# A change to a kernel

A Trainium2 kernel in Tile for eight cores. Each change is traced through the code before it is run; then its result is given, and at the end why.

## The inputs

From the reference program:

~~~python
kernel_name = 'mk_seq_preln_d1_jaxref_r2_1cf509'
_drawn_inputs = setup_float32
def setup_float32(seed: int=0):
    np.random.seed(seed)
    _w = jnp.asarray
    def _L0_attn_setup():
        import jax, jax.numpy as jnp
        import numpy as np
        key = jax.random.key(0)
        ks = jax.random.split(key, 5)
        B, S, D = (2, 1024, 512)
        scale = 0.02
        return {'x': jax.random.normal(ks[0], (B, S, D), dtype=jnp.float32), 'q_proj_weight': jax.random.normal(ks[1], (D, D), dtype=jnp.float32) * scale, 'k_proj_weight': jax.random.normal(ks[2], (D, D), dtype=jnp.float32) * scale, 'v_proj_weight': jax.random.normal(ks[3], (D, D), dtype=jnp.float32) * scale, 'o_proj_weight': jax.random.normal(ks[4], (D, D), dtype=jnp.float32) * scale}
    _L0_attn_in = _L0_attn_setup()
    def _L0_ffn_setup():
        import jax, jax.numpy as jnp
        import numpy as np
        FP8_MAX = 448.0
        def quant_fp8(x):
            amax = jnp.max(jnp.abs(x)).astype(jnp.float32)
            scale = jnp.minimum(FP8_MAX / jnp.maximum(amax, 1e-12), FP8_MAX)
            x_fp8 = jnp.clip(x * scale, -FP8_MAX, FP8_MAX).astype(jnp.float8_e4m3fn)
            return (x_fp8, 1.0 / scale)
        key = jax.random.key(0)
        k1, k2, k3 = jax.random.split(key, 3)
        B, S, IN, OUT = (4, 4096, 512, 512)
        input = jax.random.normal(k1, (B, S, IN), dtype=jnp.float32)
        bound = 1.0 / np.sqrt(IN)
        weight = jax.random.uniform(k2, (OUT, IN), dtype=jnp.float32, minval=-bound, maxval=bound)
        bias = jax.random.uniform(k3, (OUT,), dtype=jnp.float32, minval=-bound, maxval=bound)
        return {'input': input, 'weight': weight, 'bias': bias}
    _L0_ffn_in = _L0_ffn_setup()
    _d = {'L0_attn_x': _L0_attn_in['x'], 'L0_attn_q_proj_weight': _L0_attn_in['q_proj_weight'], 'L0_attn_k_proj_weight': _L0_attn_in['k_proj_weight'], 'L0_attn_v_proj_weight': _L0_attn_in['v_proj_weight'], 'L0_attn_o_proj_weight': _L0_attn_in['o_proj_weight'], 'L0_ffn_weight': _L0_ffn_in['weight'], 'L0_ffn_bias': _L0_ffn_in['bias']}
    _x0 = _d['L0_attn_x']
    _d['L0_attn_x'] = jax.random.normal(jax.random.fold_in(jax.random.key(0), 1), (8, 1024, 512), dtype=_x0.dtype)
    del _x0
    return _d
def setup_float32(seed=0):
    import zlib
    import numpy as np
    out = dict(_drawn_inputs(seed))
    spreads = {}
    factors = {'L0_attn_q_proj_weight': 8.0,
     'L0_attn_k_proj_weight': 8.0,
     'L0_attn_v_proj_weight': 2.849,
     'L0_attn_o_proj_weight': 2.816,
     'L0_ffn_bias': 4.124}
    for name, (base, spread) in spreads.items():
        noise = np.random.default_rng([zlib.crc32(name.encode()), seed]).standard_normal(out[name].shape)
        drawn = base * np.exp(spread * noise) if base else spread * noise
        out[name] = jnp.asarray(drawn.astype(out[name].dtype))
    for name, factor in factors.items():
        out[name] = (out[name] * factor).astype(out[name].dtype)
    return out
def setup_inputs():
    return {k: jnp.asarray(v).astype(jnp.bfloat16) for k, v in setup_float32(0).items()}
~~~

## The kernel

This version passes the check below.

~~~python
import functools
from contextlib import ExitStack
import ml_dtypes
import numpy as np
import concourse.bass as bass
from concourse import mybir
from concourse.libnrt import (
    PhysicalAddress,
    get_dma_mask_from_physical,
    logical_to_physical_core_id,
)
F32 = mybir.dt.float32
BF16 = mybir.dt.bfloat16
U16 = mybir.dt.uint16
ALU = mybir.AluOpType
ACTF = mybir.ActivationFunctionType
AX = mybir.AxisListType
GROUPS = [list(range(8))]
NODE = 128
HEADS = 16
HD = 32
SCALE = float(HD) ** -0.5
OFFSET = 65.0 / SCALE
def input_shard_spec():
    return {"L0_attn_x": (("core_a", "core_b", "hbm"), None, None)}
@functools.cache
def _route(node_id_4, phys):
    phys_of = [logical_to_physical_core_id(lg, node_id_4, trn_type="TRN2") for lg in range(NODE)]
    lg = phys_of.index(phys)
    root = phys_of[lg - lg % 8]
    return lg % 8, root, get_dma_mask_from_physical(phys, root)
def kernel(tc, ins, outs):
    nc = tc.nc
    x_d = ins["L0_attn_x"]
    w_d = {
        "q": ins["L0_attn_q_proj_weight"],
        "k": ins["L0_attn_k_proj_weight"],
        "v": ins["L0_attn_v_proj_weight"],
        "o": ins["L0_attn_o_proj_weight"],
        "f": ins["L0_ffn_weight"],
    }
    b_d = ins["L0_ffn_bias"]
    out = outs[0]
    with (
        tc.tile_pool(name="const", bufs=1) as const,
        tc.tile_pool(name="big", bufs=1) as big,
        tc.tile_pool(name="work", bufs=3) as work,
        tc.tile_pool(name="ptile", bufs=12) as ptile,
        tc.tile_pool(name="ps", bufs=5, space=bass.MemoryType.PSUM) as ps,
        tc.tile_pool(name="pbg", bufs=2, space=bass.MemoryType.PSUM) as pbg,
        tc.tile_pool(name="pav", bufs=1, space=bass.MemoryType.PSUM) as pav,
        ExitStack() as early_stack,
    ):
        early = early_stack.enter_context(tc.tile_pool(name="early", bufs=1))
        def inline(arr, name):
            d = nc.inline_tensor(arr.astype(ml_dtypes.bfloat16), name=f"{name}_c")
            t = const.tile([128, 128], BF16, name=name)
            return t, d
        low = np.tril(np.ones((128, 128), bool))
        ident, ident_d = inline(np.eye(128), "ident")
        tri, tri_d = inline(np.where(low, 0.0, -1e30), "tri")
        triT, triT_d = inline(np.where(low.T, 0.0, -1e30), "triT")
        identf_d = nc.inline_tensor(np.eye(128, dtype=np.float32), name="identf_c")
        identf = const.tile([128, 128], F32, name="identf")
        biasb = const.tile([128, 512], BF16, name="biasb")
        xs = early.tile([128, 8, 512], BF16, name="xs")
        x_r = x_d[0].rearrange("(t p) d -> p t d", p=128)
        wn = {nm: early.tile([128, 4, 512], BF16, name=f"wn_{nm}") for nm in "qkvof"}
        def load_w(nm):
            nc.sync.dma_start(out=wn[nm][:], in_=w_d[nm].rearrange("(c p) d -> p c d", p=128))
        for t in range(4):
            nc.sync.dma_start(out=xs[:, t], in_=x_r[:, t])
        nc.sync.dma_start(out=ident[:], in_=ident_d[:])
        load_w("q")
        load_w("k")
        nc.sync.dma_start(out=tri[:], in_=tri_d[:])
        nc.sync.dma_start(out=triT[:], in_=triT_d[:])
        load_w("v")
        nc.sync.dma_start(out=xs[:, 4:8], in_=x_r[:, 4:8])
        load_w("o")
        load_w("f")
        nc.sync.dma_start(out=identf[:], in_=identf_d[:])
        nc.sync.dma_start(out=biasb[:], in_=b_d[:].partition_broadcast(128))
        ones = const.tile([128, 128], BF16, name="ones")
        nc.vector.memset(ones[:], 1.0)
        onesf = const.tile([1, 128], F32, name="onesf")
        nc.vector.memset(onesf[:], 1.0)
        eps = const.tile([128, 1], F32, name="eps")
        nc.vector.memset(eps[:], 1e-5)
        nc.scalar.preload_act_table_set("natural_log_exp_and_others")
        xnT = early.tile([128, 4, 1024], BF16, name="xnT")
        wT = {nm: (big if nm == "f" else early).tile([128, 4, 512], BF16, name=f"wT_{nm}") for nm in "qkvof"}
        qT = early.tile([128, 4, 1024], BF16, name="qT")
        kT = early.tile([128, 4, 1024], BF16, name="kT")
        va = early.tile([128, 8, HEADS, 34], BF16, name="va")
        nc.vector.memset(va[:, :, :, 32:33], 1.0)
        x2 = big.tile([128, 8, 512], F32, name="x2")
        hT = big.tile([128, 4, 1024], BF16, name="hT")
        amax = const.tile([128, 8], F32, name="amax")
        nmq = [const.tile([128, 4, 4, 32], BF16, name=f"nmq{i}") for i in range(2)]
        for i in range(2):
            nc.vector.memset(nmq[i][:], 0.0)
        flip = [0]
        def copy(out_ap, in_ap, eng=None):
            if eng is None:
                flip[0] ^= 1
                eng = "v" if flip[0] else "s"
            if eng == "v":
                nc.vector.tensor_copy(out=out_ap, in_=in_ap)
            else:
                nc.scalar.copy(out=out_ap, in_=in_ap)
        def bg_f32(name):
            return pbg.tile([128, 512], F32, name=name, tag="bg")
        def bg_b16(name):
            return pbg.tile([128, 8, 128], BF16, name=name, tag="bg")
        def stats(src):
            st = work.tile([128, 6], F32, name="st")
            nc.vector.bn_stats(out=st[:], in_=src)
            mv = work.tile([128, 2], F32, name="mv")
            nc.vector.bn_aggr(out=mv[:], in_=st[:])
            ln = work.tile([128, 1], F32, name="ln")
            nc.scalar.activation(ln[:], mv[:, 1:2], ACTF.Ln, bias=eps[:])
            rs = work.tile([128, 1], F32, name="rs")
            nc.scalar.activation(rs[:], ln[:], ACTF.Exp, scale=-0.5)
            return mv, rs
        def layernorm(dst, src):
            mv, rs = stats(src)
            nc.vector.tensor_scalar(
                out=dst, in0=src, scalar1=mv[:, 0:1], scalar2=rs[:], op0=ALU.subtract, op1=ALU.mult
            )
        def transpose_w(nm, src, half, eng):
            p = bg_b16("pw")
            for j in range(8):
                dc, kc = 2 * half + j // 4, j % 4
                nc.tensor.transpose(p[:, j], src[:, kc, dc * 128 : (dc + 1) * 128], ident[:])
            copy(wT[nm][:, 2 * half : 2 * half + 2].rearrange("p a (c k) -> p (a c) k", c=4), p[:], eng)
        def xn_tile(t, eng):
            xn = work.tile([128, 512], BF16, name="xn")
            layernorm(xn[:], xs[:, t])
            p = bg_b16("px")
            for dc in range(4):
                nc.tensor.transpose(p[:, dc], xn[:, dc * 128 : (dc + 1) * 128], ident[:])
            copy(xnT[:, :, t * 128 : (t + 1) * 128], p[:, 0:4], eng)
        def proj_qk(nm, g, c, eng):
            p = bg_f32("pqk")
            for dc in range(4):
                nc.tensor.matmul(
                    p[:],
                    wT[nm][:, dc, g * 128 : (g + 1) * 128],
                    xnT[:, dc, c * 512 : (c + 1) * 512],
                    start=dc == 0,
                    stop=dc == 3,
                )
            copy((qT if nm == "q" else kT)[:, g, c * 512 : (c + 1) * 512], p[:], eng)
        def proj_v(t, eng):
            p = bg_f32("pv")
            for dc in range(4):
                nc.tensor.matmul(
                    p[:], xnT[:, dc, t * 128 : (t + 1) * 128], wT["v"][:, dc], start=dc == 0, stop=dc == 3
                )
            copy(va[:, t, :, 0:32], p[:].rearrange("p (h e) -> p h e", h=HEADS), eng)
        negs = {}
        NS = 64
        kd = []
        for g in range(4):
            kd.append(early.tile([128, 4, 128], BF16, name=f"kd{g}"))
            nc.gpsimd.memset(kd[g][:], 0.0)
        def spread_k(g):
            for j in range(4):
                r = 32 * j
                nc.gpsimd.tensor_copy(out=kd[g][r : r + 32, j], in_=kT[r : r + 32, g, 0:128])
        def standin_max(g, c):
            nm = nmq[g % 2]
            for half in range(2):
                p = bg_f32("pst")
                for i in range(2):
                    q0 = c * 512 + (2 * half + i) * 128
                    nc.tensor.matmul(
                        p[:, 4 * i * NS : 4 * (i + 1) * NS],
                        qT[:, g, q0 : q0 + 128],
                        kd[g][:, :, 0:NS],
                        start=i == 0,
                        stop=i == 1,
                        skip_group_check=True,
                    )
                mx = work.tile([128, 2, 4], F32, name="mx")
                nc.vector.tensor_reduce(
                    out=mx[:], in_=p[:].rearrange("p (b h k) -> p b h k", h=4, b=2), axis=AX.X, op=ALU.max
                )
                lo = 1 if c == 0 and half == 0 else 0
                nc.vector.tensor_scalar(
                    out=nm[:, 2 * half + lo : 2 * half + 2, :, 0],
                    in0=mx[:, lo:2],
                    scalar1=-1.0,
                    scalar2=-OFFSET,
                    op0=ALU.mult,
                    op1=ALU.add,
                )
        def standin_first(g):
            nm = nmq[g % 2]
            p = bg_f32("pst")
            nc.tensor.matmul(p[:], qT[:, g, 0:128], kd[g][:].rearrange("p h k -> p (h k)"), start=True, stop=True)
            p3 = p[:].rearrange("p (h k) -> p h k", h=4)
            nc.vector.tensor_tensor(
                out=p3, in0=p3, in1=tri[:].unsqueeze(1).to_broadcast([128, 4, 128]), op=ALU.add
            )
            mx = work.tile([128, 4], F32, name="mx0")
            nc.vector.tensor_reduce(out=mx[:], in_=p3, axis=AX.X, op=ALU.max)
            nc.vector.tensor_scalar(out=nm[:, 0, :, 0], in0=mx[:], scalar1=-1.0, scalar2=None, op0=ALU.mult)
        def standin_t(g, c, eng):
            nm = nmq[g % 2]
            pt = bg_b16("ptn")
            for qb in range(4):
                nc.tensor.transpose(pt[:, qb], nm[:, qb].rearrange("p h e -> p (h e)"), ident[:])
            negT = work.tile([128, 512], BF16, name="negT")
            copy(negT[:], pt[:, 0:4].rearrange("p a b -> p (a b)"), eng)
            negs[(g, c)] = negT
        avs = {}
        attn_cs = {}
        rinv = const.tile([128, 4, 4, 8], F32, name="rinv")
        def scores(g, c, kp):
            negT = negs[(g, c // 2)]
            n0 = (c % 2) * 256
            diag = kp == c
            w = 384 if diag else 512
            sp = [ps.tile([128, 512], F32, name="s", tag="s") for j in range(4)]
            for i in range(2):
                lo = 128 if diag and i else 0
                for j in range(4):
                    r = 32 * j
                    nc.tensor.matmul(
                        sp[j][:, 256 * i : 256 * (i + 1) - lo],
                        kT[r : r + 32, g, (2 * kp + i) * 128 : (2 * kp + i + 1) * 128],
                        qT[r : r + 32, g, c * 256 + lo : (c + 1) * 256],
                        start=i == 0,
                        stop=False,
                        skip_group_check=True,
                    )
            if diag:
                for i in range(2):
                    for j in range(4):
                        r = 32 * j
                        nc.tensor.matmul(
                            sp[j][:, 256 * i : 256 + 128 * i],
                            ones[r : r + 32, :],
                            negT[r : r + 32, n0 + 128 * i : n0 + 256],
                            start=False,
                            stop=False,
                            skip_group_check=True,
                        )
                for j in range(4):
                    nc.tensor.matmul(
                        sp[j][:].rearrange("p (a b) -> p a b", a=2)[:, :, 0:128],
                        ident[:],
                        triT[:].unsqueeze(1).to_broadcast([128, 2, 128]),
                        start=False,
                        stop=True,
                        skip_group_check=True,
                    )
            else:
                for j in range(4):
                    r = 32 * j
                    nc.tensor.matmul(
                        sp[j][:].rearrange("p (a b) -> p a b", a=2),
                        ones[r : r + 32, :],
                        negT[r : r + 32, n0 : n0 + 256].unsqueeze(1).to_broadcast([32, 2, 256]),
                        start=False,
                        stop=True,
                        skip_group_check=True,
                    )
            pts = []
            for j in range(4):
                pt = ptile.tile([128, 512], BF16, name="pt")
                nc.scalar.activation(pt[:, 0:w], sp[j][:, 0:w], ACTF.Exp, scale=SCALE)
                pts.append(pt)
            return pts
        def av(g, c, kp, pts):
            diag = kp == c
            if kp == 0:
                avs[(g, c)] = pav.tile([128, 2, 4, 33], F32, name="av")
            acc = avs[(g, c)]
            for j in range(4):
                for i in range(2):
                    for qb in range(2):
                        if diag and i and not qb:
                            continue
                        o = 256 if diag and i else 256 * i + 128 * qb
                        nc.tensor.matmul(
                            acc[:, qb, j],
                            pts[j][:, o : o + 128],
                            va[:, 2 * kp + i, 4 * g + j, 0:33],
                            start=kp == 0 and j == 0 and i == 0 and qb == 0,
                            stop=diag and j == 3 and i == 1,
                            skip_group_check=True,
                        )
            if not diag:
                return
            rl = rinv[:, c, g].rearrange("p (b h) -> p b h", b=2)
            nc.vector.reciprocal(out=rl, in_=acc[:, :, :, 32])
            b0 = 2 * (c % 2)
            nc.vector.tensor_tensor(
                out=attn_cs[c // 2][:, b0 : b0 + 2, g * 128 : (g + 1) * 128].rearrange("p b (h e) -> p b h e", h=4),
                in0=acc[:, :, :, 0:32],
                in1=rl.unsqueeze(3).to_broadcast([128, 2, 4, 32]),
                op=ALU.mult,
            )
        def post_a(c, qb, eng):
            t = 4 * c + qb
            p = bg_b16("pat")
            for dc in range(4):
                nc.tensor.transpose(p[:, dc], attn_cs[c][:, qb, dc * 128 : (dc + 1) * 128], ident[:])
            aT = work.tile([128, 4, 128], BF16, name="aT")
            copy(aT[:], p[:, 0:4], eng)
            po = bg_f32("po")
            for dc in range(4):
                nc.tensor.matmul(po[:], aT[:, dc], wT["o"][:, dc], start=dc == 0, stop=dc == 3)
            nc.vector.tensor_tensor(out=x2[:, t], in0=po[:], in1=xs[:, t], op=ALU.add)
        h16s = {}
        def post_b(c, qb):
            t = 4 * c + qb
            h32 = work.tile([128, 512], F32, name="h32")
            layernorm(h32[:], x2[:, t])
            h16 = work.tile([128, 512], BF16, name="h16")
            nc.gpsimd.tensor_copy(out=h16[:], in_=h32[:])
            nc.vector.tensor_reduce(
                out=amax[:, t : t + 1], in_=h32[:], axis=AX.X, op=ALU.max, apply_absolute_value=True
            )
            nc.gpsimd.tensor_tensor(out=x2[:, t], in0=x2[:, t], in1=biasb[:], op=ALU.add)
            h16s[t] = h16
        def post_c(c, qb, eng):
            t = 4 * c + qb
            ph = bg_b16("ph")
            for dc in range(4):
                nc.tensor.transpose(ph[:, dc], h16s[t][:, dc * 128 : (dc + 1) * 128], ident[:])
            copy(hT[:, :, t * 128 : (t + 1) * 128], ph[:, 0:4], eng)
        def part_max(dst, col):
            p = bg_f32("pm")
            nc.tensor.transpose(p[0:1, 0:128], col, identf[:])
            nc.vector.tensor_reduce(out=dst, in_=p[0:1, 0:128], axis=AX.X, op=ALU.max)
        def quant_scale(sc, am):
            a = work.tile([1, 1], F32, name="qa")
            nc.vector.tensor_scalar(out=a[:], in0=am, scalar1=1e-12, scalar2=None, op0=ALU.max)
            nc.vector.reciprocal(out=a[:], in_=a[:])
            nc.vector.tensor_scalar(out=sc[:, 0:1], in0=a[:], scalar1=448.0, scalar2=448.0, op0=ALU.mult, op1=ALU.min)
            nc.vector.reciprocal(out=sc[:, 1:2], in_=sc[:, 0:1])
        def bcast(sc, name):
            p = bg_f32("pb")
            nc.tensor.matmul(p[:, 0:2], onesf[:], sc, start=True, stop=True)
            dst = const.tile([128, 2], F32, name=name)
            nc.vector.tensor_copy(out=dst[:], in_=p[:, 0:2])
            return dst
        def round_e4m3(dst, src, scale, shape):
            y = work.tile(shape, BF16, name="qy", tag=f"qy{shape}")
            nc.vector.tensor_scalar(out=y[:], in0=src, scalar1=scale, scalar2=448.0, op0=ALU.mult, op1=ALU.min)
            m = work.tile(shape, BF16, name="qm", tag=f"qm{shape}")
            nc.vector.tensor_scalar(out=y[:], in0=y[:], scalar1=-448.0, scalar2=None, op0=ALU.max)
            nc.vector.tensor_scalar(
                out=m[:].bitcast(U16), in0=y[:].bitcast(U16), scalar1=0x7F80, scalar2=None, op0=ALU.bitwise_and
            )
            nc.vector.tensor_scalar(
                out=m[:], in0=m[:], scalar1=2.0**-6, scalar2=24.0, op0=ALU.max, op1=ALU.mult
            )
            nc.vector.tensor_tensor(out=y[:], in0=y[:], in1=m[:], op=ALU.add)
            nc.vector.tensor_tensor(out=dst, in0=y[:], in1=m[:], op=ALU.subtract)
        for t in range(4):
            xn_tile(t, "v")
        for nm in "qk":
            for half in range(2):
                transpose_w(nm, wn[nm], half, "sv"[half])
            proj_qk(nm, 0, 0, "s")
        spread_k(0)
        standin_first(0)
        standin_max(0, 0)
        standin_t(0, 0, "v")
        for half in range(2):
            transpose_w("v", wn["v"], half, "sv"[half])
        for t in range(2):
            proj_v(t, "s")
        wsc1 = const.tile([1, 2], F32, name="wsc1")
        wq = early.tile([128, 4, 512], BF16, name="wq")
        wsc = []
        def ffn_w_amax():
            am = work.tile([128, 1], F32, name="am")
            nc.vector.tensor_reduce(
                out=am[:],
                in_=wn["f"][:].rearrange("p a b -> p (a b)"),
                axis=AX.X,
                op=ALU.max,
                apply_absolute_value=True,
            )
            wam = work.tile([1, 1], F32, name="wam")
            part_max(wam[:], am[:])
            quant_scale(wsc1, wam[:])
            wsc.append(bcast(wsc1[:], "wsc"))
        def ffn_w_quant(kc):
            round_e4m3(wq[:, kc], wn["f"][:, kc], wsc[0][:, 0:1], [128, 512])
        P = functools.partial
        bg = {}
        def put(b, *fns):
            bg.setdefault(b, []).extend(fns)
        put(0, P(proj_v, 2, "s"))
        put(1, P(proj_v, 3, "s"))
        for g in range(1, 4):
            b = 3 * (g - 1)
            put(b, P(proj_qk, "q", g, 0, "s"), P(proj_qk, "k", g, 0, "s"), P(spread_k, g))
            put(b + 1, P(standin_first, g), P(standin_max, g, 0))
            put(b + 2, P(standin_t, g, 0, "v"))
        for t in range(4):
            put(3 + t, P(xn_tile, 4 + t, "v"))
        put(9, P(proj_qk, "q", 0, 1, "s"), P(proj_qk, "k", 0, 1, "s"))
        put(10, P(standin_max, 0, 1))
        put(11, P(standin_t, 0, 1, "v"))
        put(12, P(proj_v, 4, "s"))
        put(13, P(proj_v, 5, "s"))
        put(15, P(proj_v, 6, "s"))
        put(16, P(proj_v, 7, "s"))
        put(14, P(transpose_w, "o", wn["o"], 0, "v"))
        put(17, P(transpose_w, "o", wn["o"], 1, "v"))
        for g in range(1, 4):
            b = 12 + 7 * (g - 1)
            put(b + 2, P(proj_qk, "q", g, 1, "v"))
            put(b + 3, P(proj_qk, "k", g, 1, "v"))
            put(b + 4, P(standin_max, g, 1))
            put(b + 5, P(standin_t, g, 1, "v"))
        for qb in range(4):
            put(20 + 3 * qb, P(post_a, 0, qb, "v"))
            put(21 + 3 * qb, P(post_b, 0, qb))
            put(23 + 3 * qb, P(post_c, 0, qb, "v"))
        put(21, ffn_w_amax)
        for kc in range(4):
            put(22 + 2 * kc, P(ffn_w_quant, kc))
        put(31, P(transpose_w, "f", wq, 0, "v"))
        put(34, P(transpose_w, "f", wq, 1, "v"))
        for qb in range(2):
            put(37 + qb, P(post_a, 1, qb, "v"), P(post_b, 1, qb))
        put(39, P(post_c, 1, 0, "v"))
        batches = [
            (g, c, kp) for half in range(2) for g in range(4) for c in (2 * half, 2 * half + 1) for kp in range(c + 1)
        ]
        prev = None
        for i, (g, c, kp) in enumerate(batches):
            if c // 2 not in attn_cs:
                attn_cs[c // 2] = work.tile([128, 4, 512], BF16, name="attn_c", bufs=2)
            cur = scores(g, c, kp)
            for fn in bg.get(i, []):
                fn()
            if prev is not None:
                av(*batches[i - 1], prev)
            prev = cur
        av(*batches[-1], prev)
        for qb in range(2, 4):
            post_a(1, qb, "s")
            post_b(1, qb)
        for qb in range(1, 4):
            post_c(1, qb, "s")
        am1 = work.tile([128, 1], F32, name="am1")
        nc.vector.tensor_reduce(out=am1[:], in_=amax[:], axis=AX.X, op=ALU.max)
        mine = const.tile([1, 1], F32, name="mine")
        part_max(mine[:], am1[:])
        every = const.tile([1, 8, 1], F32, name="every")
        with tc.collective(replica_groups=GROUPS, shared_outs=[every[:]], sems=1) as cc:
            inc = cc.remote_dma_broadcast_einops(
                every[:], mine[:], remote_sem=cc.sems[0], repeat="R p f -> S p R f"
            )
            cc.wait_inc(cc.sems[0], inc, acquire=[every[:]])
        gam = work.tile([1, 1], F32, name="gam")
        nc.vector.tensor_reduce(out=gam[:], in_=every[:].rearrange("p r f -> p (r f)"), axis=AX.X, op=ALU.max)
        xsc1 = const.tile([1, 2], F32, name="xsc1")
        quant_scale(xsc1, gam[:])
        nc.vector.tensor_tensor(out=xsc1[:, 1:2], in0=xsc1[:, 1:2], in1=wsc1[:, 1:2], op=ALU.mult)
        xsc = bcast(xsc1[:], "xsc")
        yo = big.tile([128, 8, 512], BF16, name="yo")
        for t in range(8):
            qx = work.tile([128, 4, 128], BF16, name="qx")
            round_e4m3(qx[:], hT[:, :, t * 128 : (t + 1) * 128], xsc[:, 0:1], [128, 4, 128])
            p = bg_f32("pf")
            for dc in range(4):
                nc.tensor.matmul(p[:], qx[:, dc], wT["f"][:, dc], start=dc == 0, stop=dc == 3)
            nc.vector.scalar_tensor_tensor(
                out=yo[:, t], in0=p[:], scalar=xsc[:, 1:2], in1=x2[:, t], op0=ALU.mult, op1=ALU.add
            )
        early_stack.close()
        late = early_stack.enter_context(tc.tile_pool(name="late", bufs=1))
        NP = 4
        TP = 8 // NP
        gat = [late.tile([128, 7, TP * 512], BF16, name=f"gat{i}") for i in range(NP)]
        o_r = out.rearrange("b (t p) d -> b p t d", p=128)
        with tc.collective(replica_groups=GROUPS, shared_outs=[g_[:] for g_ in gat], sems=NP) as cc:
            for arm in tc.SwitchCoreId([mybir.EngineType.Pool, mybir.EngineType.SP], n=4 * NODE):
                rank, root, mask = _route(arm.node_id_4 & 1, arm.pa.phys)
                if rank == 0:
                    cc.wait_entry_barrier(synchronizes=[])
                    for t in range(0, 8, 2):
                        nc.sync.dma_start(out=o_r[0, :, t : t + 2], in_=yo[:, t : t + 2])
                    for i in range(NP):
                        cc.wait_inc(cc.sems[i], 7 * 8, acquire=[gat[i][:]])
                        for r in range(7):
                            nc.sync.dma_start(
                                out=o_r[r + 1, :, i * TP : (i + 1) * TP],
                                in_=gat[i][:, r].rearrange("p (t d) -> p t d", t=TP),
                            )
                    continue
                pa = PhysicalAddress.from_phys(root)
                half = [e for e in range(16) if mask >> e & 1][:8]
                for i in range(NP):
                    cc.remote_dma(
                        gat[i][:, rank - 1],
                        yo[:, i * TP : (i + 1) * TP].rearrange("p t d -> p (t d)"),
                        remote_sem=cc.sems[i],
                        pid=pa.pnc,
                        routing_id=arm.pa.rid,
                        dma_engine_mask=sum(1 << e for e in half),
                    )
~~~

## The check

Each version is built for the chip and then run in the instruction-level simulator with its race detector on. The run must end, and the outputs must be finite and agree with the reference within bounds. A version can fail by a data race, a semaphore race, a deadlock, NaN or inf, wrong values, a read of memory that it has not written, or a refusal by the build. The simulator fills memory that was never written with NaN and refuses most reads of bytes that still belong to an earlier tile. Tile gives a tile its slot at its first write; tiles of one tag take their slots in the order in which the code first writes them, while other ready work may be reordered; a deadlock over slots is found when the kernel is built.

## Change 1, to the kernel above

~~~diff
--- before.py
+++ after.py
@@ -81,6 +81,8 @@
         load_w("f")
         nc.sync.dma_start(out=identf[:], in_=identf_d[:])
         nc.sync.dma_start(out=biasb[:], in_=b_d[:].partition_broadcast(128))
+        junk = const.tile([128, 512], BF16, name="junk")
+        nc.gpsimd.memset(junk[:], 0.0)
         ones = const.tile([128, 128], BF16, name="ones")
         nc.vector.memset(ones[:], 1.0)
         onesf = const.tile([1, 128], F32, name="onesf")
@@ -96,7 +98,8 @@
         nc.vector.memset(va[:, :, :, 32:33], 1.0)
         x2 = big.tile([128, 8, 512], F32, name="x2")
         hT = big.tile([128, 4, 1024], BF16, name="hT")
-        amax = const.tile([128, 8], F32, name="amax")
+        amax = const.tile([128, 9], F32, name="amax")
+        nc.vector.memset(amax[:, 8:9], 1e-12)
         nmq = [const.tile([128, 4, 4, 32], BF16, name=f"nmq{i}") for i in range(2)]
         for i in range(2):
             nc.vector.memset(nmq[i][:], 0.0)
@@ -169,6 +172,14 @@
             for j in range(4):
                 r = 32 * j
                 nc.gpsimd.tensor_copy(out=kd[g][r : r + 32, j], in_=kT[r : r + 32, g, 0:128])
+        def proj_k_first():
+            p = bg_f32("pqk")
+            for dc in range(4):
+                nc.tensor.matmul(p[:], wT["k"][:, dc, 0:128], xnT[:, dc, 0:512], start=dc == 0, stop=dc == 3)
+            for j in range(4):
+                r = 32 * j
+                copy(kd[0][r : r + 32, j], p[r : r + 32, 0:128], "sv"[j % 2])
+            copy(kT[:, 0, 0:512], p[:], "s")
         def standin_max(g, c):
             nm = nmq[g % 2]
             for half in range(2):
@@ -304,27 +315,43 @@
                 in1=rl.unsqueeze(3).to_broadcast([128, 2, 4, 32]),
                 op=ALU.mult,
             )
-        def post_a(c, qb, eng):
+        aTs = {}
+        pos = {}
+        def post_t(c, qb, eng, dcs=range(4)):
             t = 4 * c + qb
+            if t not in aTs:
+                aTs[t] = work.tile([128, 4, 128], BF16, name="aT")
             p = bg_b16("pat")
-            for dc in range(4):
-                nc.tensor.transpose(p[:, dc], attn_cs[c][:, qb, dc * 128 : (dc + 1) * 128], ident[:])
-            aT = work.tile([128, 4, 128], BF16, name="aT")
-            copy(aT[:], p[:, 0:4], eng)
-            po = bg_f32("po")
-            for dc in range(4):
-                nc.tensor.matmul(po[:], aT[:, dc], wT["o"][:, dc], start=dc == 0, stop=dc == 3)
-            nc.vector.tensor_tensor(out=x2[:, t], in0=po[:], in1=xs[:, t], op=ALU.add)
+            for i, dc in enumerate(dcs):
+                nc.tensor.transpose(p[:, i], attn_cs[c][:, qb, dc * 128 : (dc + 1) * 128], ident[:])
+            copy(aTs[t][:, dcs[0] : dcs[-1] + 1], p[:, 0 : len(dcs)], eng)
+        def post_o(c, qb, dcs=range(4)):
+            t = 4 * c + qb
+            if t not in pos:
+                pos[t] = bg_f32("po")
+            for dc in dcs:
+                nc.tensor.matmul(pos[t][:], aTs[t][:, dc], wT["o"][:, dc], start=dc == 0, stop=dc == 3)
+        def post_x(c, qb):
+            t = 4 * c + qb
+            nc.vector.tensor_tensor(out=x2[:, t], in0=pos[t][:], in1=xs[:, t], op=ALU.add)
         h16s = {}
-        def post_b(c, qb):
+        def post_b(c, qb, last=False):
             t = 4 * c + qb
             h32 = work.tile([128, 512], F32, name="h32")
-            layernorm(h32[:], x2[:, t])
+            if last:
+                mv, rs = stats(x2[:, t])
+                nb = work.tile([128, 1], F32, name="nb")
+                nc.vector.scalar_tensor_tensor(
+                    out=nb[:], in0=mv[:, 0:1], scalar=-1.0, in1=rs[:], op0=ALU.mult, op1=ALU.mult
+                )
+                nc.scalar.activation(h32[:], x2[:, t], ACTF.Identity, bias=nb[:], scale=rs[:])
+            else:
+                layernorm(h32[:], x2[:, t])
+            nc.vector.tensor_reduce(
+                out=amax[:, t : t + 1], in_=h32[:], axis=AX.X, op=ALU.max, apply_absolute_value=True
+            )
             h16 = work.tile([128, 512], BF16, name="h16")
             nc.gpsimd.tensor_copy(out=h16[:], in_=h32[:])
-            nc.vector.tensor_reduce(
-                out=amax[:, t : t + 1], in_=h32[:], axis=AX.X, op=ALU.max, apply_absolute_value=True
-            )
             nc.gpsimd.tensor_tensor(out=x2[:, t], in0=x2[:, t], in1=biasb[:], op=ALU.add)
             h16s[t] = h16
         def post_c(c, qb, eng):
@@ -349,31 +376,37 @@
             dst = const.tile([128, 2], F32, name=name)
             nc.vector.tensor_copy(out=dst[:], in_=p[:, 0:2])
             return dst
-        def round_e4m3(dst, src, scale, shape):
+        def round_e4m3(eng, dst, src, scale, shape):
             y = work.tile(shape, BF16, name="qy", tag=f"qy{shape}")
-            nc.vector.tensor_scalar(out=y[:], in0=src, scalar1=scale, scalar2=448.0, op0=ALU.mult, op1=ALU.min)
+            eng.tensor_scalar(out=y[:], in0=src, scalar1=scale, scalar2=448.0, op0=ALU.mult, op1=ALU.min)
             m = work.tile(shape, BF16, name="qm", tag=f"qm{shape}")
-            nc.vector.tensor_scalar(out=y[:], in0=y[:], scalar1=-448.0, scalar2=None, op0=ALU.max)
+            eng.tensor_scalar(out=y[:], in0=y[:], scalar1=-448.0, scalar2=None, op0=ALU.max)
             nc.vector.tensor_scalar(
                 out=m[:].bitcast(U16), in0=y[:].bitcast(U16), scalar1=0x7F80, scalar2=None, op0=ALU.bitwise_and
             )
-            nc.vector.tensor_scalar(
-                out=m[:], in0=m[:], scalar1=2.0**-6, scalar2=24.0, op0=ALU.max, op1=ALU.mult
-            )
-            nc.vector.tensor_tensor(out=y[:], in0=y[:], in1=m[:], op=ALU.add)
-            nc.vector.tensor_tensor(out=dst, in0=y[:], in1=m[:], op=ALU.subtract)
+            eng.tensor_scalar(out=m[:], in0=m[:], scalar1=2.0**-6, scalar2=24.0, op0=ALU.max, op1=ALU.mult)
+            eng.tensor_tensor(out=y[:], in0=y[:], in1=m[:], op=ALU.add)
+            eng.tensor_tensor(out=dst, in0=y[:], in1=m[:], op=ALU.subtract)
+        def warm(n):
+            p = bg_f32("pw")
+            for _ in range(n):
+                nc.tensor.matmul(p[:], junk[:, 0:128], junk[:], start=True, stop=True, skip_group_check=True)
+        order = ExitStack()
+        order.enter_context(tc.manual_schedule(engines={mybir.EngineType.PE}))
+        warm(9)
         for t in range(4):
             xn_tile(t, "v")
-        for nm in "qk":
-            for half in range(2):
-                transpose_w(nm, wn[nm], half, "sv"[half])
-            proj_qk(nm, 0, 0, "s")
-        spread_k(0)
+        for half in range(2):
+            transpose_w("q", wn["q"], half, "sv"[half])
+        proj_qk("q", 0, 0, "s")
+        for half in range(2):
+            transpose_w("k", wn["k"], half, "sv"[half])
+        proj_k_first()
+        transpose_w("v", wn["v"], 0, "s")
         standin_first(0)
         standin_max(0, 0)
+        transpose_w("v", wn["v"], 1, "s")
         standin_t(0, 0, "v")
-        for half in range(2):
-            transpose_w("v", wn["v"], half, "sv"[half])
         for t in range(2):
             proj_v(t, "s")
         wsc1 = const.tile([1, 2], F32, name="wsc1")
@@ -393,7 +426,7 @@
             quant_scale(wsc1, wam[:])
             wsc.append(bcast(wsc1[:], "wsc"))
         def ffn_w_quant(kc):
-            round_e4m3(wq[:, kc], wn["f"][:, kc], wsc[0][:, 0:1], [128, 512])
+            round_e4m3(nc.gpsimd, wq[:, kc], wn["f"][:, kc], wsc[0][:, 0:1], [128, 512])
         P = functools.partial
         bg = {}
         def put(b, *fns):
@@ -410,11 +443,9 @@
         put(9, P(proj_qk, "q", 0, 1, "s"), P(proj_qk, "k", 0, 1, "s"))
         put(10, P(standin_max, 0, 1))
         put(11, P(standin_t, 0, 1, "v"))
-        put(12, P(proj_v, 4, "s"))
-        put(13, P(proj_v, 5, "s"))
-        put(15, P(proj_v, 6, "s"))
-        put(16, P(proj_v, 7, "s"))
-        put(14, P(transpose_w, "o", wn["o"], 0, "v"))
+        for t in range(4):
+            put(12 + t, P(proj_v, 4 + t, "v"))
+        put(16, P(transpose_w, "o", wn["o"], 0, "v"))
         put(17, P(transpose_w, "o", wn["o"], 1, "v"))
         for g in range(1, 4):
             b = 12 + 7 * (g - 1)
@@ -423,17 +454,19 @@
             put(b + 4, P(standin_max, g, 1))
             put(b + 5, P(standin_t, g, 1, "v"))
         for qb in range(4):
-            put(20 + 3 * qb, P(post_a, 0, qb, "v"))
-            put(21 + 3 * qb, P(post_b, 0, qb))
-            put(23 + 3 * qb, P(post_c, 0, qb, "v"))
-        put(21, ffn_w_amax)
+            b = 19 + 4 * qb
+            put(b, P(post_t, 0, qb, "v"))
+            put(b + 1, P(post_o, 0, qb), P(post_x, 0, qb))
+            put(b + 2, P(post_b, 0, qb))
+            put(b + 4, P(post_c, 0, qb, "v"))
+        put(20, ffn_w_amax)
         for kc in range(4):
-            put(22 + 2 * kc, P(ffn_w_quant, kc))
-        put(31, P(transpose_w, "f", wq, 0, "v"))
-        put(34, P(transpose_w, "f", wq, 1, "v"))
-        for qb in range(2):
-            put(37 + qb, P(post_a, 1, qb, "v"), P(post_b, 1, qb))
-        put(39, P(post_c, 1, 0, "v"))
+            put(21 + kc, P(ffn_w_quant, kc))
+        put(34, P(transpose_w, "f", wq, 0, "v"))
+        put(35, P(transpose_w, "f", wq, 1, "v"))
+        put(37, P(post_t, 1, 0, "v"), P(post_t, 1, 1, "v"))
+        put(38, P(post_o, 1, 0), P(post_x, 1, 0), P(post_b, 1, 0))
+        put(39, P(post_o, 1, 1), P(post_x, 1, 1), P(post_b, 1, 1))
         batches = [
             (g, c, kp) for half in range(2) for g in range(4) for c in (2 * half, 2 * half + 1) for kp in range(c + 1)
         ]
@@ -442,16 +475,23 @@
             if c // 2 not in attn_cs:
                 attn_cs[c // 2] = work.tile([128, 4, 512], BF16, name="attn_c", bufs=2)
             cur = scores(g, c, kp)
+            if prev is not None:
+                av(*batches[i - 1], prev)
             for fn in bg.get(i, []):
                 fn()
-            if prev is not None:
-                av(*batches[i - 1], prev)
             prev = cur
+        for qb in (2, 3):
+            post_t(1, qb, "v", range(3))
+        for qb in (2, 3):
+            post_o(1, qb, range(3))
         av(*batches[-1], prev)
-        for qb in range(2, 4):
-            post_a(1, qb, "s")
-            post_b(1, qb)
-        for qb in range(1, 4):
+        for qb in (2, 3):
+            post_t(1, qb, "v" if qb == 2 else "s", range(3, 4))
+        for qb in (2, 3):
+            post_o(1, qb, range(3, 4))
+            post_x(1, qb)
+            post_b(1, qb, True)
+        for qb in range(4):
             post_c(1, qb, "s")
         am1 = work.tile([128, 1], F32, name="am1")
         nc.vector.tensor_reduce(out=am1[:], in_=amax[:], axis=AX.X, op=ALU.max)
@@ -463,42 +503,57 @@
                 every[:], mine[:], remote_sem=cc.sems[0], repeat="R p f -> S p R f"
             )
             cc.wait_inc(cc.sems[0], inc, acquire=[every[:]])
-        gam = work.tile([1, 1], F32, name="gam")
-        nc.vector.tensor_reduce(out=gam[:], in_=every[:].rearrange("p r f -> p (r f)"), axis=AX.X, op=ALU.max)
-        xsc1 = const.tile([1, 2], F32, name="xsc1")
-        quant_scale(xsc1, gam[:])
-        nc.vector.tensor_tensor(out=xsc1[:, 1:2], in0=xsc1[:, 1:2], in1=wsc1[:, 1:2], op=ALU.mult)
-        xsc = bcast(xsc1[:], "xsc")
+        warm(6)
+        pg = bg_f32("pg")
+        nc.tensor.matmul(pg[:, 0:8], onesf[:], every[:].rearrange("p r f -> p (r f)"), start=True, stop=True)
+        xsc = const.tile([128, 2], F32, name="xsc")
+        gam = const.tile([128, 1], F32, name="gam")
+        nc.vector.tensor_reduce(out=gam[:], in_=pg[:, 0:8], axis=AX.X, op=ALU.max)
+        nc.vector.reciprocal(out=gam[:], in_=gam[:])
+        nc.vector.tensor_scalar(
+            out=xsc[:, 0:1], in0=gam[:], scalar1=448.0, scalar2=448.0, op0=ALU.mult, op1=ALU.min
+        )
+        order.enter_context(tc.manual_schedule(engines={mybir.EngineType.DVE}))
         yo = big.tile([128, 8, 512], BF16, name="yo")
-        for t in range(8):
+        pfs = {}
+        def ffn_q(t):
             qx = work.tile([128, 4, 128], BF16, name="qx")
-            round_e4m3(qx[:], hT[:, :, t * 128 : (t + 1) * 128], xsc[:, 0:1], [128, 4, 128])
-            p = bg_f32("pf")
+            round_e4m3(nc.vector, qx[:], hT[:, :, t * 128 : (t + 1) * 128], xsc[:, 0:1], [128, 4, 128])
+            pfs[t] = bg_f32("pf")
             for dc in range(4):
-                nc.tensor.matmul(p[:], qx[:, dc], wT["f"][:, dc], start=dc == 0, stop=dc == 3)
+                nc.tensor.matmul(pfs[t][:], qx[:, dc], wT["f"][:, dc], start=dc == 0, stop=dc == 3)
+        def ffn_y(t):
             nc.vector.scalar_tensor_tensor(
-                out=yo[:, t], in0=p[:], scalar=xsc[:, 1:2], in1=x2[:, t], op0=ALU.mult, op1=ALU.add
-            )
+                out=yo[:, t], in0=pfs[t][:], scalar=xsc[:, 1:2], in1=x2[:, t], op0=ALU.mult, op1=ALU.add
+            )
+        ffn_q(0)
+        nc.vector.reciprocal(out=xsc[:, 1:2], in_=xsc[:, 0:1])
+        nc.vector.tensor_tensor(out=xsc[:, 1:2], in0=xsc[:, 1:2], in1=wsc[0][:, 1:2], op=ALU.mult)
+        for t in range(1, 8):
+            ffn_q(t)
+            ffn_y(t - 1)
+        ffn_y(7)
+        order.close()
         early_stack.close()
         late = early_stack.enter_context(tc.tile_pool(name="late", bufs=1))
-        NP = 4
+        NP = 8
         TP = 8 // NP
         gat = [late.tile([128, 7, TP * 512], BF16, name=f"gat{i}") for i in range(NP)]
-        o_r = out.rearrange("b (t p) d -> b p t d", p=128)
+        o_r = out.rearrange("b (t p) d -> p b t d", p=128)
         with tc.collective(replica_groups=GROUPS, shared_outs=[g_[:] for g_ in gat], sems=NP) as cc:
             for arm in tc.SwitchCoreId([mybir.EngineType.Pool, mybir.EngineType.SP], n=4 * NODE):
                 rank, root, mask = _route(arm.node_id_4 & 1, arm.pa.phys)
                 if rank == 0:
                     cc.wait_entry_barrier(synchronizes=[])
-                    for t in range(0, 8, 2):
-                        nc.sync.dma_start(out=o_r[0, :, t : t + 2], in_=yo[:, t : t + 2])
                     for i in range(NP):
+                        nc.sync.dma_start(
+                            out=o_r[:, 0, i * TP : (i + 1) * TP], in_=yo[:, i * TP : (i + 1) * TP]
+                        )
                         cc.wait_inc(cc.sems[i], 7 * 8, acquire=[gat[i][:]])
-                        for r in range(7):
-                            nc.sync.dma_start(
-                                out=o_r[r + 1, :, i * TP : (i + 1) * TP],
-                                in_=gat[i][:, r].rearrange("p (t d) -> p t d", t=TP),
-                            )
+                        nc.sync.dma_start(
+                            out=o_r[:, 1:8, i * TP : (i + 1) * TP],
+                            in_=gat[i][:].rearrange("p r (t d) -> p r t d", t=TP),
+                        )
                     continue
                 pa = PhysicalAddress.from_phys(root)
                 half = [e for e in range(16) if mask >> e & 1][:8]
~~~

### Trace

1. The diff, hunk by hunk.
   - `junk` [128, 512] is added in `const`, zeroed on gpsimd.
   - `amax` grows to 9 columns, column 8 set to 1e-12.
   - `proj_k_first` writes `kd[0]` and `kT` from a `bg` PSUM tile.
   - `post_a` splits into `post_t`, `post_o` and `post_x`, with the dicts `aTs` and `pos`; `post_b` gains `last`.
   - `round_e4m3` takes an engine; `warm` is added; manual order is set for PE, and later for DVE.
   - The prologue is reordered, and `ffn_w_quant` goes to gpsimd.
   - The `put` table is renumbered.
   - In the batch loop `av` now runs before the background functions; the loop's tail is split by `dcs`.
   - The global max goes through a matmul into `pg`; the FFN loop is pipelined by one tile.
   - `NP` becomes 8, and the output DMAs are merged.
   - No hunk touches the pool line `tc.tile_pool(name="pbg", bufs=2, ...)`.

2. `junk`, `amax` and `warm`. `junk` is written by `nc.gpsimd.memset(junk[:], 0.0)` before `warm(9)` reads it. `warm` writes one `bg` tile nine times, each with `start=True`, and nothing reads it; its slot goes back after the ninth matmul. The final reduce over `amax[:]` covers column 8, which the memset wrote, and columns 0 to 7 are written by eight `post_b` calls (t 0 to 3 in batches, 4 and 5 at 38 and 39, 6 and 7 in the tail). Each byte has a writer.

3. `proj_k_first`. Are the operands legal? The copies go `p[r : r + 32, 0:128]` to `kd[0][r : r + 32, j]`, with r = 0, 32, 64, 96, on ScalarE and VectorE, both of which may read PSUM. GpSimd, which the Trainium skill's PSUM page bars from PSUM, does only the memset of `kd[0]`, and that whole-tile write precedes the copies in the code. `kT[:, 0, 0:512]` is still written before `scores(0, 0, 0)`. Nothing is missing.

4. The `round_e4m3` operands. On gpsimd the inputs are `wn["f"]`, `wsc[0]`, `y` and `m`, all SBUF. The bitwise step stays on `nc.vector`. `ffn_w_amax` at batch 20 appends `wsc[0]` before batch 21 uses it. `wq` blocks 0 to 3 come at batches 21 to 24, and `transpose_w("f", ...)` at 34 and 35. This order holds.

5. The batch loop, in PE code order. Half 0 is 4 × 3 = 12 batches (0 to 11), half 1 is 4 × 7 = 28 (12 to 39). Does the earlier `av` read `va` too soon? Batch 2 (g 0, c 1, kp 1) needs `va` 2 and 3; its `av` runs at i = 3, and they are written at 0 and 1. Batch 14 (c 2, kp 2) needs 4 and 5; its `av` is at i = 15, written at 12 and 13. Batch 18 (c 3, kp 3) needs 6 and 7; its `av` is at i = 19, written at 14 and 15. The `negs` entries for g = 1, half 1 come at 17, and batch 19 reads them. The `wT["o"]` halves at 16 and 17 precede `post_o(0, 0)` at 20. Nothing is read before its writer.

6. Are the attention columns ready for the split tail? `post_t(1, qb, "v", range(3))` with qb 2 and 3 reads groups 0 to 2 of c = 3. Group 2's c = 3 batches are 29 to 32, so the last `av` ran at i = 33. Group 3's column is written by `av(*batches[-1], prev)`, after which `range(3, 4)` reads it. The data order is right.

7. The `h16` tiles: `work` has 3 buffers, and `post_b` for t = 4, 5, 6, 7 all precede `post_c(1, 0)`. Can the fourth block? `h16` of t = 7 waits for the transposes of t = 4. Those transposes stand on PE after `post_o(1, 3, range(3, 4))`, which depends on `aTs[7]` and not on `h16`. `post_x` and the `amax` reduce of t = 7 also do not need `h16`. So no cycle comes from here. `h32` has three slots and each is read and released within its own call.

8. The `bg` slots in the tail. All helpers share the tag: `pbg.tile([128, 512], F32, name=name, tag="bg")` and `bg_b16` with the same tag, so two slots serve both. Is there enough room? By hand:
   - `post_t(1, 2, "v", range(3))`: `pat` takes a slot, gets 3 transposes, is copied to `aTs[6][:, 0:3]`, and is released.
   - `post_t(1, 3, "v", range(3))`: likewise for `aTs[7]`.
   - `post_o(1, 2, range(3))`: `pos[6] = bg_f32("po")`; the dc = 0 matmul writes it, so it takes slot A. Its last access is `post_x(1, 2)`.
   - `post_o(1, 3, range(3))`: `pos[7]` takes slot B. Its last access is `post_x(1, 3)`.
   - `av(*batches[-1], prev)` uses `pav`, a different pool.
   - `post_t(1, 2, "v", range(3, 4))`: `p = bg_b16("pat")`, and the transpose into `p[:, 0]` is its first write. It needs a third `bg` slot.

9. Can A or B come free before that transpose? A is released after `post_x(1, 2)`, which reads `pos[6]` after its dc = 3 matmul. That matmul is in `post_o(1, 2, range(3, 4))` and reads `aTs[6][:, 3]`. `aTs[6][:, 3]` is written only by `copy(aTs[t][:, dcs[0] : dcs[-1] + 1], p[:, 0 : len(dcs)], eng)` with `dcs = range(3, 4)`, whose source is the very `pat` tile waiting for a slot. B is the same through `pos[7]` and `aTs[7][:, 3]`, whose `pat` is later still in the tag's order. So `pat` waits for `pos[6]` or `pos[7]`, and both wait for `pat`.

10. Can reordering escape the cycle? Tiles of one tag are first written in code order, so `pat` for dc = 3 comes after both `pos` tiles. The two `pos` tiles cannot be delayed, because `order.enter_context(tc.manual_schedule(engines={mybir.EngineType.PE}))` is active from before `warm(9)` until `order.close()` after the FFN, and the first-write order alone already puts them ahead. In the passing code `post_a` held one `po` at a time, after its `pat` had been copied out. Here no schedule works: it is a certain slot deadlock at build time.

11. The remaining places. In the FFN, `ffn_q(1)` holds `pfs[0]` and `pfs[1]`, then `ffn_y(0)` frees one before `ffn_q(2)`: two slots suffice there. `xsc[:, 0:1]` is written before `ffn_q(0)`, and `xsc[:, 1:2]` before `ffn_y(0)`. Eight `gat` tiles of 7 × 512 × 2 = 7168 bytes sum to the same 57,344 bytes as the four before. `sems=NP` follows to 8, and `wait_inc(cc.sems[i], 7 * 8)` still matches seven senders with eight engines each.

12. Weighing. Operands, readiness of data and the output gather show no fault. The `bg` cycle of steps 8 and 9 holds on every schedule and meets the build before any simulation. The forecast is a deadlock over the two `bg` slots, reported when the kernel is built, at the dc = 3 `pat` tile of t = 6.

Verdict before the run: it deadlocks (chance of passing: 3 in 100).

### Result

The version deadlocked.

~~~text
concourse.bass_interp.DeadlockException: Deadlock detected!
Tile pat_2725 (needed by I-2726, InstMatmult from kernel.py::326) is waiting for a slot of tag 'bg' of pool 'pbg' (bufs=2); all of that tag's slots are held by po_2703, po_2707.
If the tiles on a line above must be live at the same time, raise bufs= for their tag or give some of them another tag.
Core 0, ins I-2727, InstTensorCopy from kernel.py::112 deadlocked waiting for instruction I-2726, InstMatmult from kernel.py::326 to complete in instruction I-2727
Core 0, ins I-2729, InstMatmult from kernel.py::326 deadlocked waiting for instruction I-2726, InstMatmult from kernel.py::326 to start in instruction I-2729
Core 0, ins I-2730, InstTensorCopy from kernel.py::114 deadlocked waiting for instruction I-2729, InstMatmult from kernel.py::326 to complete in instruction I-2730
Core 0, ins I-2730, InstTensorCopy from kernel.py::114 deadlocked waiting for instruction I-2726, InstMatmult from kernel.py::326 to start in instruction I-2730
Core 0, ins I-2731, InstMatmult from kernel.py::333 deadlocked waiting for instruction I-2727, InstTensorCopy from kernel.py::112 to complete in instruction I-2731
Core 0, ins I-2731, InstMatmult from kernel.py::333 deadlocked waiting for instruction I-2729, InstMatmult from kernel.py::326 to start in instruction I-2731
Core 0, ins I-2732, InstTensorTensor from kernel.py::336 deadlocked waiting for instruction I-2731, InstMatmult from kernel.py::333 to complete in instruction I-2732
Core 0, ins I-2735, InstBNStats from kernel.py::121 deadlocked waiting for instruction I-2732, InstTensorTensor from kernel.py::336 to complete in instruction I-2735
Core 0, ins I-2737, InstBNStatsAggregate from kernel.py::123 deadlocked waiting for instruction I-2735, InstBNStats from kernel.py::121 to complete in instruction I-2737
Core 0, ins I-2739, InstActivation from kernel.py::125 deadlocked waiting for i
~~~

## Trying a fix

Steps 8 and 9 found it: `pat_2725`, first written by I-2726, lacks a `bg` slot because `po_2703` and `po_2707` are `pos[6]` and `pos[7]`. The two split accumulators need banks outside `bg`; `ps` has them once the last scores are exponentiated, and all eight banks are assigned.

~~~diff
--- before.py
+++ after.py
@@ -329,5 +329,8 @@
             t = 4 * c + qb
             if t not in pos:
-                pos[t] = bg_f32("po")
+                if len(dcs) < 4:
+                    pos[t] = ps.tile([128, 512], F32, name="po", tag="s")
+                else:
+                    pos[t] = bg_f32("po")
             for dc in dcs:
                 nc.tensor.matmul(pos[t][:], aTs[t][:, dc], wT["o"][:, dc], start=dc == 0, stop=dc == 3)
~~~

The split `po` tiles follow the last four score tiles in tag `s`, whose five slots return after exponentials that need nothing from the tail. Both `bg` slots then serve the dc = 3 `pat` tiles, and PSUM stays at eight banks. The risks are the group check on banks last used by diagonal scores, and a later fault, in the two manual orders or the eight-part gather, that the deadlock hid; both look smaller than the cure. Chance of passing: 82 in 100.

The patched version passed the check.

The pass confirms that the `bg` cycle was the only fault the check found, though the patched version was not run on a chip. The patch cures it and keeps the split. Its price is that one of the two `po` tiles waits for an `Exp` of the last scores, since those scores fill four of the five `ps` slots. By the same slot count the dc = 3 `pat` tiles could have moved to `ps` instead, but that was not run.

## Why change 1 failed

The statement of the check gives the rule: tiles of one tag are first written in code order, so a later tile cannot overtake the open ones that need it. Before the change, `post_a` copied its `pat` out before it made `po`, and finished `po` in the same call. The three pools total 5 + 2 + 1 = 8 one-bank tiles, all the banks that the Trainium skill's PSUM page gives, so `bufs` of `pbg` had no room to grow.

On a chip. The build stops while the instructions are being ordered, so no program exists and nothing reaches a chip.

The trace in hindsight. Steps 8 to 10 decided it, and the message bore out the place forecast. It prints the chain for t = 6 through `post_x` (I-2732) and on into the statistics of `post_b`, where the printed text breaks off. For t = 7 it shows only the transpose and the copy, so the rest of that link is read from the code. The counts hold on recount: 12 + 28 = 40 batches, group 2's c = 3 at batches 29 to 32, and 8 × 7168 = 57,344 bytes of `gat` against 4 × 14,336 before. The patched version keeps every other changed line, and its pass agrees with steps 2 to 7 and 11, which found no fault there. The trace named no second fault, and none appeared.

To carry over. When a helper is split so that an accumulator stays open across calls, count the live tiles of its PSUM tag at each later first write, and check whether an open accumulator can close only through a new tile of that same tag.
